# Start-up input loading: per-group semaphores, load order, queue assignment of small inputs, and the waits that follow

A Trainium2 kernel in raw Bass, reviewed for correctness before it was run.

## The reference

~~~python
import numpy as np
import jax
import jax.numpy as jnp
def _softmax(x, axis=-1):
    return jax.nn.softmax(x, axis=axis)
def _gelu(x):
    return jax.nn.gelu(x, approximate=True)
def _silu(x):
    return jax.nn.silu(x)
def _sigmoid(x):
    return jax.nn.sigmoid(x)
def _layernorm(x, axis=-1, eps=1e-05):
    m = jnp.mean(x, axis=axis, keepdims=True)
    v = jnp.var(x, axis=axis, keepdims=True)
    return (x - m) / jnp.sqrt(v + eps)
def _scatter_add(tgt, idx, src, axis=0):
    return tgt.at[idx].add(src)
def _segment_sum(src, seg, n):
    return jax.ops.segment_sum(src, seg, n)
kernel_name = 'mk_gps_d1_gnn_r8_0906a6'
def setup_inputs(seed: int=0):
    np.random.seed(seed)
    _w = jnp.asarray
    def _rec_inputs():
        import jax
        import jax.numpy as jnp
        _gk = jax.random.key(seed)
        x = -5.39e-05 + 0.9998 * jax.random.normal(jax.random.fold_in(_gk, 1), (12500, 256), jnp.float32)
        _s = jax.random.randint(jax.random.fold_in(_gk, 2), (100000,), 0, 12500, jnp.int32)
        _d = jax.random.randint(jax.random.fold_in(_gk, 3), (100000,), 0, 12500, jnp.int32)
        _loop = jnp.arange(12500, dtype=jnp.int32)
        src = jnp.concatenate([_s, _d, _loop])
        dst = jnp.concatenate([_d, _s, _loop])
        _o = jnp.argsort(dst, stable=True)
        src = src[_o]
        dst = dst[_o]
        return (x, src, dst)
    x, src, dst = _rec_inputs()
    def _L0_gnn_setup():
        import jax, jax.numpy as jnp
        import numpy as np
        NUM_NODES = 12500
        IN_CH = 256
        HIDDEN = 128
        OUT_CH = 256
        NUM_EDGES = 400000
        def gcn_conv(x, W, b, src, dst, num_nodes):
            h = x @ W
            loop = jnp.arange(num_nodes, dtype=src.dtype)
            s = jnp.concatenate([src, loop])
            d = jnp.concatenate([dst, loop])
            deg = jax.ops.segment_sum(jnp.ones_like(d, dtype=h.dtype), d, num_segments=num_nodes)
            dinv = jnp.where(deg > 0, jax.lax.rsqrt(deg), 0.0)
            norm = dinv[s] * dinv[d]
            msg = h[s] * norm[:, None]
            out = jax.ops.segment_sum(msg, d, num_segments=num_nodes)
            return out + b
        key = jax.random.key(seed)
        k1, k2, k3, k4 = jax.random.split(key, 4)
        edge_index = jax.random.randint(k1, (2, NUM_EDGES), 0, NUM_NODES, dtype=jnp.int64)
        node_features = jax.random.normal(k2, (NUM_NODES, IN_CH), dtype=jnp.float32)
        W1 = jax.random.normal(k3, (IN_CH, HIDDEN), dtype=jnp.float32) * (1.0 / np.sqrt(IN_CH))
        b1 = jnp.zeros((HIDDEN,), dtype=jnp.float32)
        W2 = jax.random.normal(k4, (HIDDEN, OUT_CH), dtype=jnp.float32) * (1.0 / np.sqrt(HIDDEN))
        b2 = jnp.zeros((OUT_CH,), dtype=jnp.float32)
        return {'node_features': node_features, 'W1': W1, 'b1': b1, 'W2': W2, 'b2': b2, 'edge_index': edge_index}
    _L0_gnn_all = _L0_gnn_setup()
    _L0_gnn_in = {k: v for k, v in _L0_gnn_all.items() if k in ('W1', 'b1', 'W2', 'b2')}
    del _L0_gnn_all
    def _L0_mix_setup():
        import jax, jax.numpy as jnp
        import numpy as np
        BN_EPS = 1e-05
        key = jax.random.key(seed)
        ks = jax.random.split(key, 4)
        B, N, D = (8, 1024, 256)
        outD = 256
        s = 1.0 / np.sqrt(D)
        return {'feature': jax.random.normal(ks[0], (B, N, D), dtype=jnp.float32), 'W_qk': jax.random.normal(ks[1], (2, D, D), dtype=jnp.float32) * s, 'b_qk': jnp.zeros((2, D), dtype=jnp.float32), 'W_v': jax.random.normal(ks[2], (D, outD), dtype=jnp.float32) * s, 'b_v': jnp.zeros((outD,), dtype=jnp.float32), 'gamma': jnp.ones((D,), dtype=jnp.float32), 'beta': jnp.zeros((D,), dtype=jnp.float32)}
    _L0_mix_all = _L0_mix_setup()
    _L0_mix_in = {k: v for k, v in _L0_mix_all.items() if k in ('W_qk', 'b_qk', 'W_v', 'b_v', 'gamma', 'beta')}
    del _L0_mix_all
    def _L0_ffn_setup():
        import jax, jax.numpy as jnp
        import numpy as np
        B, S, D = (8, 512, 256)
        H = 4 * D
        CAPACITY = 0.5
        key = jax.random.key(seed)
        ks = jax.random.split(key, 6)
        x = jax.random.normal(ks[0], (B, S, D), dtype=jnp.float32)
        attention_mask = jnp.zeros((B, 1, 1, S), dtype=jnp.float32)
        wr = jax.random.normal(ks[1], (D, 1), dtype=jnp.float32) * 0.02
        br = jnp.zeros((1,), dtype=jnp.float32)
        w1 = jax.random.normal(ks[2], (D, H), dtype=jnp.float32) * 0.02
        b1 = jnp.zeros((H,), dtype=jnp.float32)
        w2 = jax.random.normal(ks[3], (H, D), dtype=jnp.float32) * 0.02
        b2 = jnp.zeros((D,), dtype=jnp.float32)
        return {'x': x, 'attention_mask': attention_mask, 'wr': wr, 'br': br, 'w1': w1, 'b1': b1, 'w2': w2, 'b2': b2}
    _L0_ffn_all = _L0_ffn_setup()
    _L0_ffn_in = {k: v for k, v in _L0_ffn_all.items() if k in ('attention_mask', 'wr', 'br', 'w1', 'b1', 'w2', 'b2')}
    del _L0_ffn_all
    return {'x': x, 'src': src, 'dst': dst, 'L0_gnn_W1': _L0_gnn_in['W1'], 'L0_gnn_b1': _L0_gnn_in['b1'], 'L0_gnn_W2': _L0_gnn_in['W2'], 'L0_gnn_b2': _L0_gnn_in['b2'], 'L0_mix_W_qk': _L0_mix_in['W_qk'], 'L0_mix_b_qk': _L0_mix_in['b_qk'], 'L0_mix_W_v': _L0_mix_in['W_v'], 'L0_mix_b_v': _L0_mix_in['b_v'], 'L0_mix_gamma': _L0_mix_in['gamma'], 'L0_mix_beta': _L0_mix_in['beta'], 'L0_ffn_attention_mask': _L0_ffn_in['attention_mask'], 'L0_ffn_wr': _L0_ffn_in['wr'], 'L0_ffn_br': _L0_ffn_in['br'], 'L0_ffn_w1': _L0_ffn_in['w1'], 'L0_ffn_b1': _L0_ffn_in['b1'], 'L0_ffn_w2': _L0_ffn_in['w2'], 'L0_ffn_b2': _L0_ffn_in['b2']}
def reference(x, src, dst, L0_gnn_W1, L0_gnn_b1, L0_gnn_W2, L0_gnn_b2, L0_mix_W_qk, L0_mix_b_qk, L0_mix_W_v, L0_mix_b_v, L0_mix_gamma, L0_mix_beta, L0_ffn_attention_mask, L0_ffn_wr, L0_ffn_br, L0_ffn_w1, L0_ffn_b1, L0_ffn_w2, L0_ffn_b2):
    import jax
    import jax.numpy as jnp
    def _L0_gnn_ref(node_features, W1, b1, W2, b2, edge_index):
        import jax, jax.numpy as jnp
        import numpy as np
        NUM_NODES = 12500
        IN_CH = 256
        HIDDEN = 128
        OUT_CH = 256
        NUM_EDGES = 400000
        def gcn_conv(x, W, b, src, dst, num_nodes):
            h = x @ W
            loop = jnp.arange(num_nodes, dtype=src.dtype)
            s = jnp.concatenate([src, loop])
            d = jnp.concatenate([dst, loop])
            deg = jax.ops.segment_sum(jnp.ones_like(d, dtype=h.dtype), d, num_segments=num_nodes)
            dinv = jnp.where(deg > 0, jax.lax.rsqrt(deg), 0.0)
            norm = dinv[s] * dinv[d]
            msg = h[s] * norm[:, None]
            out = jax.ops.segment_sum(msg, d, num_segments=num_nodes)
            return out + b
        src, dst = (edge_index[0], edge_index[1])
        x = gcn_conv(node_features, W1, b1, src, dst, NUM_NODES)
        x = jax.nn.relu(x)
        x = gcn_conv(x, W2, b2, src, dst, NUM_NODES)
        return x
    def _L0_mix_ref(feature, W_qk, b_qk, W_v, b_v, gamma, beta):
        import jax, jax.numpy as jnp
        import numpy as np
        BN_EPS = 1e-05
        QK = jnp.einsum('bnd,kde->bkne', feature, W_qk) + b_qk[None, :, None, :]
        value = jnp.einsum('bnd,de->bne', feature, W_v) + b_v
        query = QK[:, 0]
        key = QK[:, 1]
        sm = jax.nn.softmax(key, axis=1)
        lam = jnp.einsum('bnd,bne->bde', sm, value)
        mean = jnp.mean(lam, axis=(0, 2), keepdims=True)
        var = jnp.var(lam, axis=(0, 2), keepdims=True)
        bn = (lam - mean) * jax.lax.rsqrt(var + BN_EPS)
        bn = bn * gamma[None, :, None] + beta[None, :, None]
        return jnp.einsum('bnd,bde->bne', query, bn)
    def _L0_ffn_ref(x, attention_mask, wr, br, w1, b1, w2, b2):
        import jax, jax.numpy as jnp
        import numpy as np
        B, S, D = (8, 512, 256)
        H = 4 * D
        CAPACITY = 0.5
        b, s, d = x.shape
        weights = (jnp.einsum('bsd,do->bso', x, wr) + br)[..., 0]
        k = max(1, int(CAPACITY * s))
        kk = k - 1 if k > 1 else 1
        _, idx = jax.lax.top_k(weights, k)
        sel_idx = idx[:, :kk]
        sel = jnp.take_along_axis(x, sel_idx[:, :, None], axis=1)
        h = jax.nn.gelu(jnp.einsum('bkd,dh->bkh', sel, w1) + b1)
        y = jnp.einsum('bkh,hd->bkd', h, w2) + b2
        w_sel = jnp.take_along_axis(weights, sel_idx, axis=1)
        y = y * w_sel[..., None]
        batch_idx = jnp.arange(b)[:, None]
        processed = jnp.zeros_like(x).at[batch_idx, sel_idx].set(y)
        return processed + x
    edge_index = jnp.stack([src, dst])
    xn = _layernorm(x, axis=-1)
    x = x + _L0_gnn_ref(xn, L0_gnn_W1, L0_gnn_b1, L0_gnn_W2, L0_gnn_b2, edge_index) + _L0_mix_ref(xn[None], L0_mix_W_qk, L0_mix_b_qk, L0_mix_W_v, L0_mix_b_v, L0_mix_gamma, L0_mix_beta)[0]
    x = x + _L0_ffn_ref(_layernorm(x, axis=-1)[None], L0_ffn_attention_mask, L0_ffn_wr, L0_ffn_br, L0_ffn_w1, L0_ffn_b1, L0_ffn_w2, L0_ffn_b2)[0]
    return x
_drawn_inputs = setup_inputs
def setup_inputs(seed=0):
    import zlib
    import numpy as np
    out = dict(_drawn_inputs(seed))
    spreads = {'L0_gnn_b1': (0.0, 0.8),
     'L0_gnn_b2': (0.0, 0.8),
     'L0_mix_b_qk': (0.0, 0.1),
     'L0_mix_b_v': (0.0, 0.1),
     'L0_mix_gamma': (1.0, 0.2),
     'L0_mix_beta': (0.0, 0.1),
     'L0_ffn_b1': (0.0, 0.8),
     'L0_ffn_b2': (0.0, 0.8)}
    factors = {'L0_gnn_W1': 8.0, 'L0_gnn_W2': 7.446, 'L0_ffn_wr': 8.0, 'L0_ffn_w1': 8.0, 'L0_ffn_w2': 8.0}
    for name, (base, spread) in spreads.items():
        noise = np.random.default_rng([zlib.crc32(name.encode()), seed]).standard_normal(out[name].shape)
        drawn = base * np.exp(spread * noise) if base else spread * noise
        out[name] = jnp.asarray(drawn.astype(out[name].dtype))
    for name, factor in factors.items():
        out[name] = (out[name] * factor).astype(out[name].dtype)
    return out
~~~

## The kernel before

This version passed the check below.

Parts that the change does not touch are left out, as marked.

~~~python
import concourse.bass as bass
from concourse import mybir
from contextlib import ExitStack
import math
def gps_layer_kernel(nc, x, src, dst, W1, b1, W2, b2, W_qk, b_qk, W_v, b_v, gamma, beta, attention_mask, wr, br,
                     w1, fb1, w2, fb2, out):
    f32, bf16, i32, i16 = mybir.dt.float32, mybir.dt.bfloat16, mybir.dt.int32, mybir.dt.int16
    ALU, ACT, AX = mybir.AluOpType, mybir.ActivationFunctionType, mybir.AxisListType
    ds = bass.ds
    P = 128
    N, D = x.shape
    F = W1.shape[1]
    HID = w1.shape[1]
    E = src.shape[0]
    TILES = math.ceil(N / P)
    LAST = N - (TILES - 1) * P
    KD, KH = D // P, HID // P
    HALF = 8
    PAIR = 2 * HALF
    PAIRS = 4 * math.ceil(math.ceil(E / (PAIR * P)) / 4)
    WIN = 3
    SUB = 32
    SUBS = P // SUB
    UNIT = 2
    OH_BUFS = 4
    XN_BUFS = 4
    SETS = 4
    ROW = PAIR * P
    CHUNKS = PAIRS * PAIR
    EDGES_IN_LAST = E - (PAIRS - 1) * ROW
    PAD_NODE = TILES * P - 1
    GROUP = 14
    GROUPS = TILES // GROUP
    DEG_GROUPS = 4
    UNITS = PAIRS // UNIT // DEG_GROUPS
    KSEL = max(1, int(0.5 * N)) - 1
    EPS = 1e-5
    assert D == KD * P and F == P and HID == KH * P and GROUPS * GROUP == TILES and PAIRS <= P
    assert DEG_GROUPS * UNITS * UNIT == PAIRS and 1 < DEG_GROUPS < GROUPS - 2
    assert GROUP % XN_BUFS == 2 and 3 < UNITS < GROUP and UNITS % OH_BUFS == 1
    assert 0 < EDGES_IN_LAST <= ROW and PAD_NODE >= N
    ctx = ExitStack()
    with ctx:
        def sb(name, shape, dt=f32):
            return ctx.enter_context(nc.sbuf_tensor(name, shape, dt))
        def sem(name):
            return ctx.enter_context(nc.semaphore(name))
        table = [nc.dram_tensor(f"table{i}", [TILES * P, F], f32).ap() for i in range(2)]
        base_rows = nc.dram_tensor("base_rows", [TILES * P, D], f32).ap()
        xs = sb("xs", [P, TILES, D])
        acc = sb("acc", [P, TILES, F])
        src_idx = sb("src_idx", [P, CHUNKS + 2 * PAIR], i16)
# ... lines 53 to 61 left out
        ctl = sb("ctl", [1, PAIRS + 1, 4], i32)
        gW1 = sb("gW1", [P, KD, F])
        gW2 = sb("gW2", [P, D])
        Pmix = sb("Pmix", [P, KD, D])
        crow = sb("crow", [P, D])
        b1row = sb("b1row", [P, F])
        wrrow = sb("wrrow", [P, D])
        fb2row = sb("fb2row", [P, D])
        fb1col = sb("fb1col", [P, KH])
        brcol = sb("brcol", [P, 1])
        wide = sb("wide", [1, 1], i32)
        epscol = sb("epscol", [P, 1])
        drel = sb("drel", [P, 2, HALF])
        sm = sb("sm", [P, 64])
        ARENA = 12160
# ... lines 77 to 104 left out
        S = carve(2, HALF, P)
# ... lines 106 to 112 left out
        ET = carve(KD, P)
        En = carve(KD, P)
        Gs = carve(KD, D)
        GT = carve(KD, D)
# ... lines 117 to 120 left out
        fw2 = carve(KH, D)
        xnD = gW1[:, :, :].rearrange("p k f -> p (k f)")
        x1 = carve(D)
        ln = carve(D)
        base = carve(D)
        aggs = carve(F)
        H = carve(KH, P)
# ... lines 128 to 133 left out
        BITS = 3
        CAND = (1 << BITS) - 1
        ROUNDS = [(b, min(BITS, 31 - b)) for b in range(0, 31, BITS)][::-1]
# ... lines 137 to 145 left out
        accf = acc[:, :, :].rearrange("p t f -> p (t f)")
        src_rows_i = accf[:, 0:ROW].bitcast(i32)
        src_rows = accf[:, ROW:2 * ROW]
        dst_rows_i = accf[:, 2 * ROW:3 * ROW].bitcast(i32)
        dst_rows = accf[:, 3 * ROW:4 * ROW]
        HG = GROUP // 2
        STEPS = TILES // HG
        acc_slots = TILES * F // (HG * D)
        arena_slots = (ARENA - selection_end) // (HG * D)
        SLOTS = acc_slots + arena_slots
# ... lines 156 to 159 left out
        rng_i = sb("rng_i", [P, 4], i32)
        rrow = accf[0:1, 4 * ROW:4 * ROW + 20 * PAIRS].rearrange("p (r n) -> p r n", r=10)
        low_row = rrow[:, 5, PAIRS:2 * PAIRS]
        low_of = carve(PAIRS, start=ARENA - PAIRS)
# ... lines 164 to 167 left out
        statsA = sb("statsA", [P, GROUP, 6])
        mean2 = sb("mean2", [P, GROUP])
        ssq = sb("ssq", [P, GROUP])
        dif = sb("dif", [P, GROUP])
        bank = [ctx.enter_context(nc.psum_tensor(f"bank{i}", [P, 512], f32)) for i in range(8)]
        visit_sum = [bank[0], bank[1]]
        pT, pK, pE, pG = bank[2], bank[3], bank[4], bank[5]
        pY1, pY = bank[3], bank[4]
        pH = [bank[5], bank[6]]
        pDeg = bank[7]
        s_tail_zero = sem("x_tail_zeroed")
        s_xtail = sem("x_tail_loaded")
        s_x = sem("x_group_loaded")
        s_pad = sem("edge_padding_set")
        s_edges = sem("edges_loaded")
        s_small = sem("small_inputs_loaded")
        s_const = sem("constants_made")
        s_rowsf = sem("edge_rows_as_float")
        s_eT = sem("edges_transposed")
        s_eTe = sem("transposed_edges_evacuated")
        s_rngdone = sem("ranges_ready")
        s_rngT = sem("ranges_transposed")
        s_rcpA = sem("x_reciprocal_chain")
        s_mvA = sem("x_stats_ready")
        s_sdA = sem("x_deviation_ready")
        s_rstd = sem("x_rstd_ready")
        s_xrA = sem("scaled_x_first_pass")
# ... lines 195 to 201 left out
        s_zero = sem("zeros_made")
        s_deg = sem("degrees_summed")
        s_low = sem("first_columns_broadcast")
        s_win = sem("windows_ready")
        s_sq = sem("sqrt_degrees_ready")
        s_scaled = sem("table1_tiles_ready")
        s_tab1 = sem("table1_written")
        s_ctl = sem("control_table_ready")
        s_idx = [sem(f"indices_ready{i}") for i in range(2)]
        s_issue = sem("gathers_issued")
        s_dve = sem("vector_chain")
        s_bn = sem("x_stats_chain")
        s_passed_sp = sem("group_waits_passed")
        s_passed = sem("waits_passed")
        s_free = [sem(f"ring_half_free{i}") for i in range(2)]
        s_gath = [[sem(f"gathered{i}_{h}") for h in range(4)] for i in range(2)]
        s_drel = [[sem(f"relative_dst{i}_{h}") for h in range(2)] for i in range(2)]
        s_S = [[[sem(f"S_ready{i}_{h}_{q}") for q in range(2)] for h in range(2)] for i in range(2)]
        s_Su = [[sem(f"S_half_free{i}_{h}") for h in range(2)] for i in range(2)]
        s_sum = [[sem(f"visit_summed{i}_{h}") for h in range(2)] for i in range(2)]
        s_fl = [[sem(f"visits_added{i}_{h}") for h in range(2)] for i in range(2)]
        s_fin = sem("table2_tile_ready")
        s_fin0 = sem("table2_tile_biased")
        s_tab2 = sem("table2_written")
        s_mxn = sem("mix_xn_ready")
# ... lines 227 to 264 left out
        block = ctx.enter_context(nc.Block())
        x_tiles = x[0:(TILES - 1) * P, :].rearrange("(t p) d -> p t d", p=P)
        base_t = base_rows.rearrange("(t p) d -> p t d", p=P)
        table_t = [t.rearrange("(t p) f -> p t f", p=P) for t in table]
        out_t = out[0:(TILES - 1) * P, :].rearrange("(t p) d -> p t d", p=P)
        def row(ap, n=P):
            return ap.rearrange("(a n) -> a n", a=1).broadcast_to([n, ap.shape[0]])
        def bc(ap, shape):
# ... lines 273 to 283 left out
                lo = within((w >> 16) & 0xFF, 0, TILES - 1)
                hi = within(w >> 24, 1, TILES)
                batches.append((lo, hi, eng.snap(w & 0xFFFF)))
            rel = words[2]
            t0 = within(rel & 0x7F, 0, TILES - 1)
            f0 = eng.snap((rel >> 7) & 1)
            t1 = within((rel >> 8) & 0x7F, 0, TILES - 1)
            f1 = eng.snap((rel >> 15) & 1)
            return batches, (t0, f0), (t1, f1)
        @block.sync
        def _(sp):
            sp.wait_ge(s_pad, 2)
            full = (PAIRS - 1) * ROW
            for rows_i, e in ((dst_rows_i, dst), (src_rows_i, src)):
                sp.dma_start(rows_i[0:PAIRS - 1, :], e[0:full].rearrange("(p e) -> p e", e=ROW)).then_inc(s_edges, 16)
                sp.dma_start(rows_i[PAIRS - 1:PAIRS, 0:EDGES_IN_LAST],
                             e[full:E].rearrange("(a e) -> a e", a=1)).then_inc(s_edges, 16)
            sp.wait_ge(s_tail_zero, 1)
            sp.dma_start(xs[0:LAST, TILES - 1, :], x[(TILES - 1) * P:N, :]).then_inc(s_xtail, 16)
            with sp.Fori(0, GROUPS - 1) as g:
                sp.dma_start(xs[:, ds(g * GROUP, GROUP), :], x_tiles[:, ds(g * GROUP, GROUP), :]).then_inc(s_x, 16)
                sp.wait_ge(s_x, g * 16 + 16)
                sp.sem_inc(s_passed_sp, 1)
            sp.dma_start(xs[:, TILES - GROUP:TILES - 1, :],
                         x_tiles[:, TILES - GROUP:TILES - 1, :]).then_inc(s_x, 16)
            with sp.Fori(0, GROUPS) as g:
                sp.wait_ge(s_scaled, g + 1)
                sp.dma_start(table_t[0][:, ds(g * GROUP, GROUP), :], acc[:, ds(g * GROUP, GROUP), :]).then_inc(s_tab1, 16)
            with sp.Fori(0, TILES) as t:
                sp.wait_ge(s_fin, t + 1)
                sp.dma_start(table_t[1][:, ds(t, 1), :], acc[:, ds(t, 1), :]).then_inc(s_tab2, 16)
            sp.wait_ge(s_mixed, 1)
            sp.dma_start(fw1, w1.rearrange("(k p) h -> p k h", p=P)).then_inc(s_fw, 16)
            sp.dma_start(fw2, w2.rearrange("(k p) d -> p k d", p=P)).then_inc(s_fw, 16)
            sp.sem_inc(s_basew, 16)
            with sp.Fori(0, TILES) as t:
                sp.wait_ge(s_base, t + 1)
# ... lines 321 to 345 left out
        def _(pool):
            pool.memset(dst_rows_i[0:PAIRS, EDGES_IN_LAST:ROW], PAD_NODE).then_inc(s_pad, 1)
            pool.memset(src_rows_i[0:PAIRS, EDGES_IN_LAST:ROW], 0).then_inc(s_pad, 1)
            pool.memset(xs[:, TILES - 1, :], 0.0).then_inc(s_tail_zero, 1)
            pool.memset(ident[:, :], 0.0).then_inc(s_issue, 1)
            pool.wait_ge(s_issue, 1)
# ... lines 352 to 360 left out
            def xn_of_group(g, first):
                pool.wait_ge(s_rstd, g + 1)
                for j in range(0, GROUP, 2):
                    n = g * GROUP + j
                    if not (first and j < XN_BUFS):
                        pool.wait_ge(s_TA, n - (1 if j < 2 else XN_BUFS - 1))
                    pool.tensor_tensor(xnA[:, j % XN_BUFS, :], xs[:, ds(n, 1), :].rearrange("p a d -> p (a d)"),
                                       bc(rstd[:, ds(n, 1)], [P, D]), ALU.mult).then_inc(s_xrA, 1)
                    pool.wait_ge(s_xrA, g * (GROUP // 2) + (j // 2 + 1))
                    pool.tensor_tensor(xnA[:, j % XN_BUFS, :], xnA[:, j % XN_BUFS, :], bc(nmr[:, ds(n, 1)], [P, D]),
                                       ALU.add).then_inc(s_xnA[0], 1)
            xn_of_group(0, True)
            with pool.Fori(1, GROUPS) as g:
                xn_of_group(g, False)
            def gather_layer(layer):
                with pool.Fori(0, PAIRS // SETS) as gg:
                    for i in range(SETS):
                        pool.wait_ge(s_idx[layer], gg * SETS + (i + 1))
                        pool.sem_inc(s_issue, 1)
                        for h in range(2):
                            pool.wait_ge(s_free[layer], gg * (2 * SETS) + (2 * i + h + 1))
                            pool.sem_inc(s_issue, 1)
                            quarter = 2 * (i % 2) + h
                            for k in range(HALF):
                                c = h * HALF + k
                                pool.indirect_dma_start(
                                    ring[:, quarter * HALF + k, :], None, table[layer],
                                    bass.IndirectOffsetOnAxis(ap=idx_now[:, i, c:c + 1], axis=0),
                                ).then_inc(s_gath[layer][quarter], 16)
            pool.wait_ge(s_tab1, 16 * GROUPS)
            gather_layer(0)
            pool.wait_ge(s_tab2, 16 * TILES)
            gather_layer(1)
        @block.scalar
        def _(act):
            act.dma_start(gW1[:, :, :], W1.rearrange("(k p) f -> p k f", p=P)).then_inc(s_small, 16)
            act.dma_start(gW2[:, :], W2).then_inc(s_small, 16)
            act.dma_start(b1row[:, :], row(b1)).then_inc(s_small, 16)
            act.dma_start(crow[:, :], row(b2)).then_inc(s_small, 16)
            act.dma_start(wrrow[:, :], row(wr.rearrange("d o -> (d o)"))).then_inc(s_small, 16)
            act.dma_start(fb2row[:, :], row(fb2)).then_inc(s_small, 16)
            act.dma_start(brcol[:, :], row(br)).then_inc(s_small, 16)
            with nc.allow_non_contiguous_dma("per-partition biases"):
                act.dma_start(fb1col[:, :], fb1.rearrange("(k p) -> p k", p=P)).then_inc(s_small, 16)
                act.dma_start(sm[:, 8:10], gamma.rearrange("(k p) -> p k", p=P)).then_inc(s_small, 16)
                act.dma_start(sm[:, 10:12], beta.rearrange("(k p) -> p k", p=P)).then_inc(s_small, 16)
                act.dma_start(sm[:, 12:14], b_qk[0, :].rearrange("(k p) -> p k", p=P)).then_inc(s_small, 16)
                act.dma_start(sm[:, 14:16], b_qk[1, :].rearrange("(k p) -> p k", p=P)).then_inc(s_small, 16)
            for e in range(2):
                for b in range(PAIR // 4):
                    i = e * (PAIR // 4) + b
                    act.wait_ge(s_eT, i + 1)
                    view = bank[i % 2][:, 0:4 * PAIRS].rearrange("p (c g) -> p g c", g=PAIRS)
                    to = (dst_of if e == 0 else src_idx)[:, 0:CHUNKS].rearrange("p (g c) -> p g c", c=PAIR)
                    act.activation(to[:, :, 4 * b:4 * b + 4], view, ACT.Copy).then_inc(s_eTe, 1)
            def tile_a(g, j, first):
                n = g * GROUP + j
                if not (first and j < XN_BUFS):
                    act.wait_ge(s_TA, n - (1 if j < 2 else XN_BUFS - 1))
                act.activation(xnA[:, j % XN_BUFS, :], xs[:, ds(n, 1), :].rearrange("p a d -> p (a d)"), ACT.Identity,
                               bias=nmr[:, ds(n, 1)], scale=rstd[:, ds(n, 1)]).then_inc(s_xnA[1], 1)
            def tile_b(g, j, first):
# ... lines 423 to 446 left out
                        deviations(g + 1)
            deviations(0)
            group(0, True, False)
            with act.Fori(1, DEG_GROUPS) as g:
                group(g, False, False)
            act.wait_ge(s_deg, 1)
            for j in range(SUBS):
                last = act.activation(dinv[j * SUB:(j + 1) * SUB, :], pDeg[0:SUB, j:SUBS * TILES:SUBS], ACT.Sqrt, bias=1.0)
            last.then_inc(s_sq, 1)
            with act.Fori(DEG_GROUPS, GROUPS - 1) as g:
                group(g, False, False)
            group(GROUPS - 1, False, True)
            act.wait_ge(s_tab1, 16 * GROUPS)
            act.dma_start(Wk, W_qk[1].rearrange("(k p) e -> p k e", p=P)).then_inc(s_mz, 16)
            act.dma_start(Wq, W_qk[0].rearrange("(k p) e -> p k e", p=P)).then_inc(s_mz, 16)
            act.dma_start(Wv, W_v.rearrange("(k p) e -> p k e", p=P)).then_inc(s_mz, 16)
            act.dma_start(bvrow, row(b_v)).then_inc(s_mz, 16)
            def mix(t, n):
                act.wait_ge(s_mG, t + 1)
                act.activation(xn, xs[:, ds(t, 1), :].rearrange("p a d -> p (a d)"), ACT.Identity,
                               bias=nmr[:, ds(t, 1)], scale=rstd[:, ds(t, 1)]).then_inc(s_mxn, 1)
                act.wait_ge(s_mT, t + 1)
                act.activation(xT.rearrange("p k n -> p (k n)"), pT[:, 0:D], ACT.Copy).then_inc(s_mTe, 1)
                act.wait_ge(s_mb, t + 1)
                act.activation(sm[:, 22:24], sm[:, 20:22], ACT.Exp)
# ... lines 472 to 488 left out
            with act.Fori(0, TILES) as t:
                act.activation(xnD, xs[:, ds(t, 1), :].rearrange("p a d -> p (a d)"), ACT.Identity,
                               bias=nmr[:, ds(t, 1)], scale=rstd[:, ds(t, 1)]).then_inc(s_dxn, 1)
                act.wait_ge(s_dT, t + 1)
# ... lines 493 to 497 left out
                for half in range(2):
                    act.wait_ge(s_h, t * 2 + (half + 1))
                    for k in range(half * (KH // 2), (half + 1) * (KH // 2)):
                        last = act.activation(H[:, k, :], pH[half][:, (k % 4) * P:(k % 4 + 1) * P],
                                              ACT.Gelu_apprx_tanh, bias=fb1col[:, k:k + 1])
                    last.then_inc(s_H, 1)
        @block.tensor
        def _(pe):
            pe.wait_ge(s_const, 4)
            for e in range(2):
                pe.wait_ge(s_rowsf, e + 1)
                rows = (dst_rows, src_rows)[e]
                for b in range(PAIR // 4):
                    i = e * (PAIR // 4) + b
# ... lines 512 to 514 left out
                        k = 4 * b + c
                        last = nc.tensor.transpose(bank[i % 2][:, c * PAIRS:(c + 1) * PAIRS],
                                                   rows[0:PAIRS, k * P:(k + 1) * P], ident[0:PAIRS, 0:PAIRS])
                    last.then_inc(s_eT, 1)
            pe.wait_ge(s_rngdone, 1)
            for i in range(4):
                last = nc.tensor.transpose(bank[6][0:1, i * P:i * P + PAIRS], rng[0:PAIRS, i:i + 1],
                                           ident[0:PAIRS, 0:PAIRS])
            last.then_inc(s_rngT, 1)
            pe.wait_ge(s_zero, 1)
            nc.tensor.matmul(bank[6][:, 0:PAIRS], ones_row, low_row, start=True, stop=True)\
              .then_inc(s_low, 1)
            pe.wait_ge(s_small, 16 * 12)
            def transposes_a(g, j, first):
                n = g * GROUP + j
                pe.wait_ge(s_xnA[j % 2], g * (GROUP // 2) + (j // 2 + 1))
                if not (first and j < 2):
                    pe.wait_ge(s_TAe, n - 1)
                for k in range(KD):
                    last = nc.tensor.transpose(bank[2 + j % 2][:, k * P:(k + 1) * P],
                                               xnA[:, j % XN_BUFS, k * P:(k + 1) * P], ident[:, :])
                last.then_inc(s_TA, 1)
            def h1_a(g, j, first):
                n = g * GROUP + j
                pe.wait_ge(s_TAe, n + 1)
                if not (first and j < 2):
                    pe.wait_ge(s_hAe, n - 1)
                for k in range(KD):
                    last = nc.tensor.matmul(bank[4 + j % 2][:, 0:F], xTA[:, j % 2, k * P:(k + 1) * P], gW1[:, k, :],
                                            start=(k == 0), stop=(k == KD - 1))
                last.then_inc(s_hA, 1)
# ... lines 546 to 584 left out
            with pe.If(span < WIN):
                nc.tensor.matmul(pDeg[0:SUB, 0:SUBS * (TILES + WIN)], zeros_b[:, 0:SUB], zeros_b, start=True, stop=False)
                group(0, True, True)
                with pe.Fori(1, DEG_GROUPS) as g:
                    group(g, False, True)
                nc.tensor.matmul(pDeg[0:SUB, 0:SUBS * (TILES + WIN)], zeros_b[:, 0:SUB], zeros_b, start=False,
                                 stop=True).then_inc(s_deg, 1)
            with pe.Else():
                group(0, True, False)
                with pe.Fori(1, DEG_GROUPS) as g:
                    group(g, False, False)
                degrees_in_full(0, True, False)
# ... lines 597 to 599 left out
                pe.wait_ge(s_ohu, 2 * PAIRS)
                pe.sem_inc(s_deg, 1)
            with pe.Fori(DEG_GROUPS, GROUPS) as g:
                group(g, False, False)
            def visit(layer, batch, gg, quarter, t):
# ... lines 605 to 633 left out
                last.then_inc(s_mK, 1)
            def mix_2(t):
                pe.wait_ge(s_mE, t + 1)
                for k in range(KD):
                    last = nc.tensor.transpose(pE[:, k * P:(k + 1) * P], ET[:, k, :], ident[:, :])
                last.then_inc(s_mET, 1)
            def mix_3(t):
                pe.wait_ge(s_mEe, t + 1)
                for k in range(KD):
                    last = nc.tensor.matmul(pG[:, k * D:(k + 1) * D], En[:, k, :], xn, start=True, stop=True)
                last.then_inc(s_mG, 1)
            pe.wait_ge(s_ctl, 1)
            pe.wait_ge(s_mz, 16 * 4)
            pe.sem_inc(s_mG, 1)
            def pair_of_layer_1(gg, par, mixing):
                g = gg * 2 + par
                (b0, b1), _, _ = read_control(pe, mybir.EngineType.PE, g)
                if mixing:
                    mix_1(g)
                visit(0, b0, gg, 2 * par, b0[0])
                if mixing:
                    mix_keys(g)
                other_visits(0, b0, gg, 2 * par)
                visit(0, b1, gg, 2 * par + 1, b1[0])
                if mixing:
                    mix_2(g)
                other_visits(0, b1, gg, 2 * par + 1)
                if mixing:
                    mix_3(g)
# ... lines 663 to 705 left out
            def ff_mixed(t):
                pe.wait_ge(s_dTe, t + 1)
                nc.tensor.matmul(pY1[:, 0:D], T3[:, 0, :], gW2[:, :], start=True, stop=False)
                for k in range(KD):
                    last = nc.tensor.matmul(pY1[:, 0:D], T3[:, k + 1, :], Pmix[:, k, :], start=False,
# ... lines 711 to 732 left out
            with pe.Fori(0, PAIRS // 2) as gg:
                for par in range(2):
                    g = gg * 2 + par
                    (b0, b1), (t0, f0), (t1, f1) = read_control(pe, mybir.EngineType.PE, g)
                    visit(1, b0, gg, 2 * par, b0[0])
                    with pe.If(f1 > 0):
# ... lines 739 to 742 left out
                    with pe.If(f0 > 0):
                        ff_mixed(t0)
                    visit(1, b1, gg, 2 * par + 1, b1[0])
                    with pe.If(f0 > 0):
                        ff_2(t0)
                    other_visits(1, b1, gg, 2 * par + 1)
                    with pe.If(f0 > 0):
                        ff_hidden(t0)
# ... lines 751 to 762 left out
            pe.wait_ge(s_part, 2 + len(ROUNDS))
            nc.tensor.matmul(bank[2][:, 0:TILES], ones_m, eq, start=True, stop=True)
            nc.tensor.matmul(bank[3][:, 0:TILES], lower, eq, start=True, stop=True)
            nc.tensor.matmul(bank[4][:, 0:1], ones_m, sm[:, 51:52], start=True, stop=True).then_inc(s_cnt, 1)
        @block.vector
        def _(dve):
            steps = [0]
            def link(ins):
                steps[0] += 1
                ins.then_inc(s_dve, 1)
                dve.wait_ge(s_dve, steps[0])
            dve.memset(epscol[:, :], EPS)
            dve.wait_ge(s_edges, 16 * 4)
            dve.tensor_copy(dst_rows[0:PAIRS, :], dst_rows_i[0:PAIRS, :]).then_inc(s_rowsf, 1)
            dve.wait_ge(s_rowsf, 1)
            dve.tensor_copy(src_rows[0:PAIRS, :], src_rows_i[0:PAIRS, :]).then_inc(s_rowsf, 1)
            halves = dst_rows[0:PAIRS, :].rearrange("p (h e) -> p h e", h=2)
            dve.tensor_reduce(rng[0:PAIRS, 0:2], halves, AX.X, ALU.min)
            link(dve.tensor_reduce(rng[0:PAIRS, 2:4], halves, AX.X, ALU.max))
            link(dve.tensor_copy(rng_i[0:PAIRS, :], rng[0:PAIRS, :]))
            link(dve.tensor_scalar(rng_i[0:PAIRS, :], rng_i[0:PAIRS, :], 7, None, ALU.arith_shift_right))
            dve.tensor_copy(rng[0:PAIRS, :], rng_i[0:PAIRS, :]).then_inc(s_rngdone, 1)
            dve.wait_ge(s_xtail, 16)
            def stats_of_group(g):
                dve.wait_ge(s_x, g * 16 + 16)
                for j in range(GROUP):
                    last = dve.bn_stats(statsA[:, j, :],
                                        xs[:, ds(g * GROUP + j, 1), :].rearrange("p a d -> p (a d)"))
                last.then_inc(s_bn, 1)
                dve.wait_ge(s_bn, g * 3 + 1)
                me, se, mo, so = (statsA[:, :, i] for i in (1, 2, 4, 5))
                dve.tensor_tensor(mean2[:, :], me, mo, ALU.add)
                dve.tensor_tensor(ssq[:, :], se, so, ALU.add)
                dve.tensor_tensor(dif[:, :], me, mo, ALU.subtract).then_inc(s_bn, 1)
                dve.wait_ge(s_bn, g * 3 + 2)
                dve.scalar_tensor_tensor(dif[:, :], dif[:, :], float(D) / 4, dif[:, :], ALU.mult, ALU.mult)\
                   .then_inc(s_bn, 1)
# ... lines 800 to 824 left out
            most_r, span_r = rrow[:, 6, PAIRS:2 * PAIRS], rrow[:, 7, PAIRS:2 * PAIRS]
            dve.tensor_tensor(m_r, lo2[:, :, 0], lo2[:, :, 1], ALU.min)
            link(dve.tensor_tensor(most_r, hi2[:, :, 0], hi2[:, :, 1], ALU.max))
            link(dve.tensor_scalar(low_row, m_r, float(SUBS), None, ALU.mult))
            dve.sem_inc(s_zero, 1)
            low2 = low_row.rearrange("p (u k) -> p u k", k=UNIT)
            dve.scalar_tensor_tensor(cols_row, low2[:, :, 1], 65536.0, low2[:, :, 0], ALU.mult, ALU.add)
            link(dve.tensor_tensor(span_r, most_r, m_r, ALU.subtract))
            link(dve.tensor_reduce(sm[0:1, 60:61], span_r, AX.X, ALU.max))
            link(dve.tensor_copy(wide[:, :], sm[0:1, 60:61]))
            dve.sem_inc(s_win, 1)
            scales_of_group(0)
            dve.wait_ge(s_eTe, 4)
# ... lines 838 to 873 left out
            def control_table():
                link(dve.memset(one_r, 1.0))
                link(dve.scalar_tensor_tensor(cnt_r, hi_r, 1.0, lo_r, ALU.add, ALU.subtract))
                for h in range(2):
                    of_h = [r.rearrange("p (g h) -> p g h", h=2)[:, :, h] for r in (vin_r, cnt_r, zero_r)]
                    link(dve.tensor_tensor_scan(of_h[0], of_h[1], of_h[2], 0.0, ALU.add, ALU.add))
                link(dve.tensor_tensor_scan(done_r[:, ::-1], m_r[:, ::-1], m_r[:, ::-1], 1e9, ALU.min, ALU.min))
                link(dve.memset(rel_r, 0.0))
                link(dve.memset(ctl[:, :, :], 0))
                link(dve.tensor_tensor_scan(rel_r[:, 2:PAIRS + 2], one_r, done_r, 0.0, ALU.add, ALU.min))
                link(dve.memset(flag_r, 0.0))
                link(dve.tensor_tensor(flag_r[:, 0:PAIRS + 1], rel_r[:, 1:PAIRS + 2], rel_r[:, 0:PAIRS + 1], ALU.subtract))
# ... lines 886 to 891 left out
                link(dve.tensor_tensor(wi, wi, hi_i, ALU.bitwise_or))
                tmp_r = rrow[:, 3, 0:PAIRS + 2]
                done_w = rrow[:, 1, 0:PAIRS + 1]
                link(dve.scalar_tensor_tensor(tmp_r, flag_r, 128.0, rel_r, ALU.mult, ALU.add))
                link(dve.scalar_tensor_tensor(done_w, tmp_r[:, 0:PAIRS + 1], 256.0, tmp_r[:, 1:PAIRS + 2], ALU.mult,
                                              ALU.add))
                dve.tensor_copy(ctl[:, :, 2:3].rearrange("p g a -> p (g a)"), done_w).then_inc(s_ctl, 1)
            span = dve.value_load(wide[0:1, 0:1], min_val=0, max_val=TILES)
            links_before = steps[0]
            with dve.If(span < WIN):
                group(0, True)
                control_table()
                with dve.Fori(1, DEG_GROUPS) as g:
                    group(g, False)
            with dve.Else():
                steps[0] = links_before
                control_table()
                with dve.Fori(1, DEG_GROUPS + 1) as g:
                    stats_of_group(g)
                    scales_of_group(g)
                in_full(0, True)
                with dve.Fori(1, PAIRS) as gg:
                    in_full(gg, False)
            def scale(g):
                gs = slice(g * GROUP, (g + 1) * GROUP)
                dve.wait_ge(s_hAe, (g + 1) * GROUP)
                dve.tensor_tensor(acc[:, gs, :], acc[:, gs, :],
                                  bc(dinv[:, gs].rearrange("p (t a) -> p t a", a=1), [P, GROUP, F]),
                                  ALU.mult).then_inc(s_scaled, 1)
            stats_of_group(DEG_GROUPS + 1)
            dve.wait_ge(s_sq, 1)
            link(dve.reciprocal(dinv[:, :], dinv[:, :]))
            scaled = 0
            for g in range(DEG_GROUPS + 1, GROUPS):
                if g > DEG_GROUPS + 1:
                    stats_of_group(g)
                scale(scaled)
                scaled += 1
                scales_of_group(g)
            for g in range(scaled, GROUPS):
                scale(g)
            dve.wait_ge(s_eTe, 8)
            dve.tensor_copy(idx_now[:, 0:2, :], src_idx[:, 0:2 * PAIR].rearrange("p (a c) -> p a c", a=2))\
               .then_inc(s_idx[0], 2)
            dve.memset(sm[:, 16:18], -3.0e38)
            dve.memset(sm[:, 18:20], 0.0)
            link(dve.memset(Gs, 0.0))
            dve.wait_ge(s_tab1, 16 * GROUPS)
            for layer in range(2):
                for h in range(2):
                    dve.sem_inc(s_Su[layer][h], TILES + 1)
                    dve.sem_inc(s_fl[layer][h], TILES + 1)
                    for started in (s_S[layer][h][0], s_S[layer][h][1], s_sum[layer][h], s_drel[layer][h]):
                        dve.sem_inc(started, TILES)
                dve.sem_inc(s_free[layer], 4)
            def build(layer, batch, g, h, t):
                v = batch[2] + t
                dve.tensor_scalar(drel[:, h, :], dst_of[:, ds(g * PAIR + h * HALF, HALF)], tile_base[:, ds(t, 1)],
                                  None, ALU.subtract).then_inc(s_drel[layer][h], 1)
                dve.wait_ge(s_drel[layer][h], v + 1)
# ... lines 952 to 965 left out
            def other_visits(layer, batch, g, h):
# ... lines 967 to 971 left out
                dve.wait_ge(s_fl[layer][h], batch[2] + hi + 1)
                dve.sem_inc(s_free[layer], 1)
            def next_indices(layer, g):
                dve.tensor_copy(idx_now[:, ds((g + 2) % SETS, 1), :].rearrange("p a c -> p (a c)"),
                                src_idx[:, ds(g * PAIR + 2 * PAIR, PAIR)]).then_inc(s_idx[layer], 1)
            def finish_layer_1(t):
                a = acc[:, ds(t, 1), :].rearrange("p a f -> p (a f)")
                di = dinv[:, ds(t, 1)]
                dve.scalar_tensor_tensor(a, a, di, b1row[:, :], ALU.mult, ALU.add).then_inc(s_fin0, 1)
                dve.wait_ge(s_fin0, t + 1)
                dve.tensor_scalar(a, a, 0.0, di, ALU.max, ALU.mult).then_inc(s_fin, 1)
            def mix_1(t, n):
# ... lines 984 to 995 left out
                step(dve.tensor_copy(sm[:, 16:18], sm[:, 30:32]))
                dve.sem_inc(s_mb, 1)
            def mix_3(t):
                dve.wait_ge(s_mE, t + 1)
# ... lines 1000 to 1007 left out
            def pair_of_layer_1(g, n, before):
                (b0, b1), (t0, f0), _ = read_control(dve, mybir.EngineType.DVE, g)
                next_indices(0, g)
                build(0, b0, g, 0, b0[0])
                build(0, b1, g, 1, b1[0])
                with dve.If(f0 > 0):
                    finish_layer_1(t0)
# ... lines 1015 to 1018 left out
                if n is not None:
                    mix_1(g, n)
                add(0, b1, 1, b1[0])
                other_visits(0, b1, g, 1)
            pair_of_layer_1(0, P, None)
            with dve.Fori(1, TILES - 1) as g:
# ... lines 1025 to 1039 left out
            for c in range(KD):
# ... lines 1041 to 1043 left out
                link(dve.tensor_copy(sm[:, 32 + c:33 + c], mv[:, 1:2]))
            dve.sem_inc(s_m3, 1)
            with dve.Fori(TILES, TILES + 1) as g:
                pair_of_layer_1(g, None, None)
# ... lines 1048 to 1059 left out
            dve.wait_ge(s_m2, 4)
            dve.tensor_tensor(crow[:, :], crow[:, :], pT[:, 0:D], ALU.add).then_inc(s_mixed, 1)
            with dve.Fori(TILES + 2, PAIRS) as g:
                pair_of_layer_1(g, None, None)
# ... lines 1064 to 1069 left out
            class Chain:
                PER = 7
# ... lines 1072 to 1078 left out
            def ff_1(t, ch):
                ch.step(t, dve.tensor_scalar(aggs, acc[:, ds(t, 1), :].rearrange("p a f -> p (a f)"), dinv[:, ds(t, 1)],
                                             None, ALU.mult))
                dve.sem_inc(s_aggs, 1)
                ch.step(t, dve.tensor_tensor(x1, xs[:, ds(t, 1), :].rearrange("p a f -> p (a f)"), crow[:, :],
                                             ALU.add))
# ... lines 1085 to 1104 left out
            def ff_3(t):
                rows = xs[:, ds(t, 1), :].rearrange("p a f -> p (a f)")
                dve.wait_ge(s_y, t + 1)
                dve.tensor_tensor(rows, pY[:, 0:D], fb2row[:, :], ALU.add).then_inc(s_yb, 1)
                dve.wait_ge(s_yb, t + 1)
                dve.tensor_scalar(rows, rows, sm[:, 43:44], None, ALU.mult).then_inc(s_wd, 1)
# ... lines 1111 to 1208 left out
_INS = ['x', 'src', 'dst', 'L0_gnn_W1', 'L0_gnn_b1', 'L0_gnn_W2', 'L0_gnn_b2', 'L0_mix_W_qk', 'L0_mix_b_qk',
        'L0_mix_W_v', 'L0_mix_b_v', 'L0_mix_gamma', 'L0_mix_beta', 'L0_ffn_attention_mask', 'L0_ffn_wr', 'L0_ffn_br',
        'L0_ffn_w1', 'L0_ffn_b1', 'L0_ffn_w2', 'L0_ffn_b2']
_OUTS = [((12500, 256), 'float32')]
def kernel(**inputs):
# ... lines 1214 to 1219 left out
    for name in _INS:
        a = _np.ascontiguousarray(inputs[name])
        arrays[f"in_{name}_dram"] = a
        args.append(nc.dram_tensor(f"in_{name}_dram", a.shape, _mybir.dt.from_np(a.dtype), kind="ExternalInput").ap())
    for i, (shape, dtype) in enumerate(_OUTS):
        dt = _mybir.dt.from_np(_np.dtype(dtype))
        args.append(nc.dram_tensor(f"out_{i}_dram", shape, dt, kind="ExternalOutput").ap())
# ... lines 1227 to 1231 left out
~~~

## The change

The change shortens the kernel's start by letting useful work begin before all inputs have landed. Destination edges are loaded and reduced first, then the first group of x, then the source edges. All seven x groups are issued without waiting, each on its own semaphore. The small weights and biases move to the end of the sync queue, so the matmuls of the first phase wait for W1 alone, and the engines that use the other inputs wait for them just before the graph aggregation. Edge rows are split at a multiple of 16 partitions so that the bulk transfer spreads over all DMA engines.

~~~diff
--- before.py
+++ after.py
@@ -176,11 +176,13 @@
         pH = [bank[5], bank[6]]
         pDeg = bank[7]
         s_tail_zero = sem("x_tail_zeroed")
         s_xtail = sem("x_tail_loaded")
-        s_x = sem("x_group_loaded")
+        s_x = [sem(f"x_group_loaded{g}") for g in range(GROUPS)]
         s_pad = sem("edge_padding_set")
-        s_edges = sem("edges_loaded")
+        s_dst = sem("dst_rows_loaded")
+        s_src = sem("src_rows_loaded")
+        s_w1 = sem("W1_loaded")
         s_small = sem("small_inputs_loaded")
         s_const = sem("constants_made")
         s_rowsf = sem("edge_rows_as_float")
         s_eT = sem("edges_transposed")
@@ -210,9 +212,8 @@
         s_idx = [sem(f"indices_ready{i}") for i in range(2)]
         s_issue = sem("gathers_issued")
         s_dve = sem("vector_chain")
         s_bn = sem("x_stats_chain")
-        s_passed_sp = sem("group_waits_passed")
         s_passed = sem("waits_passed")
         s_free = [sem(f"ring_half_free{i}") for i in range(2)]
         s_gath = [[sem(f"gathered{i}_{h}") for h in range(4)] for i in range(2)]
         s_drel = [[sem(f"relative_dst{i}_{h}") for h in range(2)] for i in range(2)]
@@ -292,21 +293,38 @@
             return batches, (t0, f0), (t1, f1)
         @block.sync
         def _(sp):
             sp.wait_ge(s_pad, 2)
+            whole = (PAIRS - 1) // 16 * 16
             full = (PAIRS - 1) * ROW
-            for rows_i, e in ((dst_rows_i, dst), (src_rows_i, src)):
-                sp.dma_start(rows_i[0:PAIRS - 1, :], e[0:full].rearrange("(p e) -> p e", e=ROW)).then_inc(s_edges, 16)
+            def load_edges(rows_i, e, landed):
+                sp.dma_start(rows_i[0:whole, :], e[0:whole * ROW].rearrange("(p e) -> p e", e=ROW)).then_inc(landed, 16)
+                sp.dma_start(rows_i[whole:PAIRS - 1, :],
+                             e[whole * ROW:full].rearrange("(p e) -> p e", e=ROW)).then_inc(landed, 16)
                 sp.dma_start(rows_i[PAIRS - 1:PAIRS, 0:EDGES_IN_LAST],
-                             e[full:E].rearrange("(a e) -> a e", a=1)).then_inc(s_edges, 16)
+                             e[full:E].rearrange("(a e) -> a e", a=1)).then_inc(landed, 16)
+            def load_x(g):
+                tiles = slice(g * GROUP, min((g + 1) * GROUP, TILES - 1))
+                sp.dma_start(xs[:, tiles, :], x_tiles[:, tiles, :]).then_inc(s_x[g], 16)
+            load_edges(dst_rows_i, dst, s_dst)
+            load_x(0)
+            load_edges(src_rows_i, src, s_src)
+            for g in range(1, GROUPS):
+                load_x(g)
             sp.wait_ge(s_tail_zero, 1)
             sp.dma_start(xs[0:LAST, TILES - 1, :], x[(TILES - 1) * P:N, :]).then_inc(s_xtail, 16)
-            with sp.Fori(0, GROUPS - 1) as g:
-                sp.dma_start(xs[:, ds(g * GROUP, GROUP), :], x_tiles[:, ds(g * GROUP, GROUP), :]).then_inc(s_x, 16)
-                sp.wait_ge(s_x, g * 16 + 16)
-                sp.sem_inc(s_passed_sp, 1)
-            sp.dma_start(xs[:, TILES - GROUP:TILES - 1, :],
-                         x_tiles[:, TILES - GROUP:TILES - 1, :]).then_inc(s_x, 16)
+            sp.dma_start(gW2[:, :], W2).then_inc(s_small, 16)
+            sp.dma_start(b1row[:, :], row(b1)).then_inc(s_small, 16)
+            sp.dma_start(crow[:, :], row(b2)).then_inc(s_small, 16)
+            sp.dma_start(wrrow[:, :], row(wr.rearrange("d o -> (d o)"))).then_inc(s_small, 16)
+            sp.dma_start(fb2row[:, :], row(fb2)).then_inc(s_small, 16)
+            sp.dma_start(brcol[:, :], row(br)).then_inc(s_small, 16)
+            with nc.allow_non_contiguous_dma("per-partition biases"):
+                sp.dma_start(fb1col[:, :], fb1.rearrange("(k p) -> p k", p=P)).then_inc(s_small, 16)
+                sp.dma_start(sm[:, 8:10], gamma.rearrange("(k p) -> p k", p=P)).then_inc(s_small, 16)
+                sp.dma_start(sm[:, 10:12], beta.rearrange("(k p) -> p k", p=P)).then_inc(s_small, 16)
+                sp.dma_start(sm[:, 12:14], b_qk[0, :].rearrange("(k p) -> p k", p=P)).then_inc(s_small, 16)
+                sp.dma_start(sm[:, 14:16], b_qk[1, :].rearrange("(k p) -> p k", p=P)).then_inc(s_small, 16)
             with sp.Fori(0, GROUPS) as g:
                 sp.wait_ge(s_scaled, g + 1)
                 sp.dma_start(table_t[0][:, ds(g * GROUP, GROUP), :], acc[:, ds(g * GROUP, GROUP), :]).then_inc(s_tab1, 16)
             with sp.Fori(0, TILES) as t:
@@ -392,21 +410,9 @@
             pool.wait_ge(s_tab2, 16 * TILES)
             gather_layer(1)
         @block.scalar
         def _(act):
-            act.dma_start(gW1[:, :, :], W1.rearrange("(k p) f -> p k f", p=P)).then_inc(s_small, 16)
-            act.dma_start(gW2[:, :], W2).then_inc(s_small, 16)
-            act.dma_start(b1row[:, :], row(b1)).then_inc(s_small, 16)
-            act.dma_start(crow[:, :], row(b2)).then_inc(s_small, 16)
-            act.dma_start(wrrow[:, :], row(wr.rearrange("d o -> (d o)"))).then_inc(s_small, 16)
-            act.dma_start(fb2row[:, :], row(fb2)).then_inc(s_small, 16)
-            act.dma_start(brcol[:, :], row(br)).then_inc(s_small, 16)
-            with nc.allow_non_contiguous_dma("per-partition biases"):
-                act.dma_start(fb1col[:, :], fb1.rearrange("(k p) -> p k", p=P)).then_inc(s_small, 16)
-                act.dma_start(sm[:, 8:10], gamma.rearrange("(k p) -> p k", p=P)).then_inc(s_small, 16)
-                act.dma_start(sm[:, 10:12], beta.rearrange("(k p) -> p k", p=P)).then_inc(s_small, 16)
-                act.dma_start(sm[:, 12:14], b_qk[0, :].rearrange("(k p) -> p k", p=P)).then_inc(s_small, 16)
-                act.dma_start(sm[:, 14:16], b_qk[1, :].rearrange("(k p) -> p k", p=P)).then_inc(s_small, 16)
+            act.dma_start(gW1[:, :, :], W1.rearrange("(k p) f -> p k f", p=P)).then_inc(s_w1, 16)
             for e in range(2):
                 for b in range(PAIR // 4):
                     i = e * (PAIR // 4) + b
                     act.wait_ge(s_eT, i + 1)
@@ -455,8 +461,9 @@
             last.then_inc(s_sq, 1)
             with act.Fori(DEG_GROUPS, GROUPS - 1) as g:
                 group(g, False, False)
             group(GROUPS - 1, False, True)
+            act.wait_ge(s_small, 16 * 11)
             act.wait_ge(s_tab1, 16 * GROUPS)
             act.dma_start(Wk, W_qk[1].rearrange("(k p) e -> p k e", p=P)).then_inc(s_mz, 16)
             act.dma_start(Wq, W_qk[0].rearrange("(k p) e -> p k e", p=P)).then_inc(s_mz, 16)
             act.dma_start(Wv, W_v.rearrange("(k p) e -> p k e", p=P)).then_inc(s_mz, 16)
@@ -523,9 +530,9 @@
             last.then_inc(s_rngT, 1)
             pe.wait_ge(s_zero, 1)
             nc.tensor.matmul(bank[6][:, 0:PAIRS], ones_row, low_row, start=True, stop=True)\
               .then_inc(s_low, 1)
-            pe.wait_ge(s_small, 16 * 12)
+            pe.wait_ge(s_w1, 16)
             def transposes_a(g, j, first):
                 n = g * GROUP + j
                 pe.wait_ge(s_xnA[j % 2], g * (GROUP // 2) + (j // 2 + 1))
                 if not (first and j < 2):
@@ -642,8 +649,9 @@
                 for k in range(KD):
                     last = nc.tensor.matmul(pG[:, k * D:(k + 1) * D], En[:, k, :], xn, start=True, stop=True)
                 last.then_inc(s_mG, 1)
             pe.wait_ge(s_ctl, 1)
+            pe.wait_ge(s_small, 16 * 11)
             pe.wait_ge(s_mz, 16 * 4)
             pe.sem_inc(s_mG, 1)
             def pair_of_layer_1(gg, par, mixing):
                 g = gg * 2 + par
@@ -771,21 +779,23 @@
                 steps[0] += 1
                 ins.then_inc(s_dve, 1)
                 dve.wait_ge(s_dve, steps[0])
             dve.memset(epscol[:, :], EPS)
-            dve.wait_ge(s_edges, 16 * 4)
+            dve.wait_ge(s_dst, 16 * 3)
             dve.tensor_copy(dst_rows[0:PAIRS, :], dst_rows_i[0:PAIRS, :]).then_inc(s_rowsf, 1)
             dve.wait_ge(s_rowsf, 1)
-            dve.tensor_copy(src_rows[0:PAIRS, :], src_rows_i[0:PAIRS, :]).then_inc(s_rowsf, 1)
             halves = dst_rows[0:PAIRS, :].rearrange("p (h e) -> p h e", h=2)
             dve.tensor_reduce(rng[0:PAIRS, 0:2], halves, AX.X, ALU.min)
             link(dve.tensor_reduce(rng[0:PAIRS, 2:4], halves, AX.X, ALU.max))
             link(dve.tensor_copy(rng_i[0:PAIRS, :], rng[0:PAIRS, :]))
             link(dve.tensor_scalar(rng_i[0:PAIRS, :], rng_i[0:PAIRS, :], 7, None, ALU.arith_shift_right))
             dve.tensor_copy(rng[0:PAIRS, :], rng_i[0:PAIRS, :]).then_inc(s_rngdone, 1)
-            dve.wait_ge(s_xtail, 16)
+            dve.wait_ge(s_src, 16 * 3)
+            dve.tensor_copy(src_rows[0:PAIRS, :], src_rows_i[0:PAIRS, :]).then_inc(s_rowsf, 1)
             def stats_of_group(g):
-                dve.wait_ge(s_x, g * 16 + 16)
+                dve.wait_ge(s_x[g], 16)
+                if g == GROUPS - 1:
+                    dve.wait_ge(s_xtail, 16)
                 for j in range(GROUP):
                     last = dve.bn_stats(statsA[:, j, :],
                                         xs[:, ds(g * GROUP + j, 1), :].rearrange("p a d -> p (a d)"))
                 last.then_inc(s_bn, 1)
@@ -900,14 +910,14 @@
             links_before = steps[0]
             with dve.If(span < WIN):
                 group(0, True)
                 control_table()
-                with dve.Fori(1, DEG_GROUPS) as g:
+                for g in range(1, DEG_GROUPS):
                     group(g, False)
             with dve.Else():
                 steps[0] = links_before
                 control_table()
-                with dve.Fori(1, DEG_GROUPS + 1) as g:
+                for g in range(1, DEG_GROUPS + 1):
                     stats_of_group(g)
                     scales_of_group(g)
                 in_full(0, True)
                 with dve.Fori(1, PAIRS) as gg:
@@ -935,8 +945,9 @@
                .then_inc(s_idx[0], 2)
             dve.memset(sm[:, 16:18], -3.0e38)
             dve.memset(sm[:, 18:20], 0.0)
             link(dve.memset(Gs, 0.0))
+            dve.wait_ge(s_small, 16 * 11)
             dve.wait_ge(s_tab1, 16 * GROUPS)
             for layer in range(2):
                 for h in range(2):
                     dve.sem_inc(s_Su[layer][h], TILES + 1)
~~~

## The check

The check is the build for the chip, then a run in the instruction-level simulator with its race detector on. The run must end, and the outputs must be finite and agree with the reference within bounds. The ways it can end:

A. it passes
B. a data race: two accesses to the same memory (SBUF, PSUM or DRAM) that nothing orders, a PSUM bank conflict among them
C. a semaphore race: a wait that different increments can meet, or an increment or clear that is not ordered with a wait and can change what the wait sees
D. deadlock or hang: instructions wait on each other for ever, whether the build finds the cycle, the simulator stops, or the run times out
E. NaN or inf turns up in an output or on the way
F. wrong values: finite, but they differ from the reference by more than the check allows
G. a read of memory that was never written or still holds another tile's data, or an access out of bounds
H. the build refuses the kernel: no space, an operand or instruction that the hardware rules do not allow, or a check of the builder such as low-precision accumulation
I. the chip stops the program with an error

## The review, before the run

Constants: TILES = 98, LAST = 84, E = 212500, PAIRS = 104, ROW = 2048, EDGES_IN_LAST = 1556, GROUPS = 7, DEG_GROUPS = 4.

**Edge loads.** `whole` = 103 // 16 * 16 = 96.
- The three transfers cover rows 0–95, 96–102, and row 103 columns 0–1555. That is every row once, and the source ranges match.
- Each list puts 48 on its own semaphore, and DVE waits for `16 * 3`. Only the full total meets that wait. The Trainium skill's DMA page says that two transfers in flight sharing a semaphore make intermediate counts meaningless; none is used here.
- The padding memsets precede both lists through `sp.wait_ge(s_pad, 2)`.

**Reordered conversion.**
- `s_rowsf` reaches 1 after the dst copy and 2 after the src copy, which matches `pe.wait_ge(s_rowsf, e + 1)`.
- The src copy now follows `s_rngdone`. PE needs `s_rowsf` 2 before it looks at `s_rngdone`, and DVE reaches the src copy without waiting on PE, so there is no cycle.
- The edge staging lives in `acc`, which ACT later overwrites with h. Source staging is tiles 0–31. The chain src DMA → `s_src` → DVE copy → `s_rowsf` → PE transpose → `s_eT` → ACT still precedes the first h evacuation.
- The range reductions of `dst_rows` precede `s_rstd` in DVE order, before ACT overwrites tiles 48–63.

**x loads.**
- `load_x` covers 14 tiles for g = 0..5 and tiles 84–96 for g = 6. Tile 97 comes from the tail DMA after `s_tail_zero`. All destinations are disjoint.
- One DMA per `s_x[g]` removes any ambiguity between groups, so the old wait inside the sync loop is not needed.
- `s_xtail` is now awaited only at `g == GROUPS - 1`. Tile 97 is member 13 of group 6, so that is its first reader. As for the group's x, ACT and Pool read it only after `s_rstd` of that group. The Pool memset reaches DVE through the same chain.

**Python lists indexed by g.**
- `s_x[g]` needs a Python integer. Both DVE loops that called `stats_of_group` from a `Fori` (directly, or probably through `group`) are unrolled.
- The branches cover groups 1–4, and the code after them covers 5 and 6. Group 0 is already static.
- `link` counts must agree between If and Else. `stats_of_group` uses `s_bn` with `g * 3`. The old `Fori` bodies could not have used `link` consistently, so unrolling leaves `steps` unchanged.

**Small inputs.**
- SP issues 6 + 5 = 11 DMAs on `s_small`. All three waits use `16 * 11`, and W1 has `s_w1`.
- The only shown reader in the first phase is `h1_a` on `gW1`, behind `pe.wait_ge(s_w1, 16)`.
- DVE readers (`b1row`, `crow`, `fb2row`) come after its new wait.
- ACT readers (`fb1col`) come after ACT's wait, and PE's `gW2` comes after PE's wait. Pool shows no reader.
- SP issues these before its `s_scaled` loop, so the waits cannot hang.
- Early DVE writes to `sm[0:1, 60:61]` and `sm[:, 16:20]` do not touch DMA columns 8–15.
- `xnD` reuses `gW1` only after PE's matmuls, which already follow the W1 DMA.

**Resources.** Semaphores grow by 7 (six for x, one for the edge split, one for W1, less `s_passed_sp`). A count of the shown declarations, estimating the hidden ones, gives about 147 against the 256 on the core that the Trainium skill's overview lists, of which some are reserved. PSUM use is unchanged, and no arithmetic changes.

**Least trust.** The delayed `s_small` wait on ACT and DVE, since a hidden early reader of those tensors would now be unordered. The shown first-phase code uses only `epscol`, `rstd`, `nmr`, `dinv` and W1, and nothing in GCN layer 1 needs a bias before aggregation. Second is a hidden use of a removed name or of `s_x` with a register.

Chances: A 86%, B 5%, C 2%, D 2%, E 0.5%, F 1%, G 1%, H 2%, I 0.5%.

Forecast: A

## The result

The version passed the check. It also gave the right result on a Trainium2 chip.

## Why

Both versions passed, so the evidence is two passing checks, one chip run of the new version and the printed code. No run removed a single guard. Every slip named below was not run.

**Seven x loads in flight.** The old sync loop waited for each group before issuing the next, so one shared semaphore could count groups. The new code issues all seven without a wait. This is sound because each has its own counter: `.then_inc(s_x[g], 16)` with `dve.wait_ge(s_x[g], 16)`. One DMA feeds each counter, so 16 means that this group has landed. With the old shared counter and `g * 16 + 16`, parts of later groups could have filled the count for an earlier one.

**The edge lists.** Three transfers feed each counter, and the wait is `16 * 3`, the whole total. Rows 0–95, 96–102 and 103 cover the 104 rows once. The padding memsets come first through `sp.wait_ge(s_pad, 2)`. Leaving the wait at `16 * 2` would have allowed reads of rows still in flight.

**The delayed source conversion.** Its staging takes tiles 0–31 of `acc`, which later hold layer-1 results. The order is `s_src`, the DVE copy, `s_rowsf` at 2, PE's source transposes, `s_eT`, then the last four of ACT's eight edge copies. Those copies come before ACT's group work in its program. Before the copy, DVE waits only for DMAs and for its own results, so no cycle forms through PE or ACT.

Suppose the copy stood after `dve.wait_ge(s_eTe, 8)`. DVE would not even reach that line: by the earlier `dve.wait_ge(s_sq, 1)` at the latest it would wait for ACT, which would still be held in its edge copies. Those need the source transposes, and PE would be held at `pe.wait_ge(s_rowsf, e + 1)` for the copy standing later in DVE's own program. That is a deadlock.

**Tile 97.** Pool's memset reaches the tail DMA through `s_tail_zero`, and the DMA reaches DVE through `s_xtail`. The wait sits under `if g == GROUPS - 1`. Group 6 covers tiles 84–97, so the wait stands before the first statistics that read tile 97. In `xn_of_group` Pool reads x of a group after `pool.wait_ge(s_rstd, g + 1)`.

**Small inputs.** The old PE wait `16 * 12` stood before the first matmuls of x. Now `pe.wait_ge(s_w1, 16)` covers `gW1`, and PE, ACT and DVE each wait for `16 * 11` before aggregation. SP issues exactly 11 such DMAs (six plus five). A wait left at `16 * 12` would never be met, because W1 no longer adds to `s_small`.

SP issues them before its loop on `s_scaled`. Had they stood after the loop on `s_fin`, DVE's wait on `s_small` would precede its `finish_layer_1` calls, and SP would sit in that loop waiting for those calls: another hang.

**Unrolled loops.** `s_x` is a Python list, so `g` must be a Python integer. Both DVE loops became `for g in range(...)`. In the Else branch `stats_of_group` runs for groups 1–4, then 5 and 6 follow. The counts `g * 3 + 1` and `g * 3 + 2` are absolute, so unrolling does not change them.

**Not settled.** The body of DVE's `group` and several readers lie in lines left out. That they keep the same counts, and that no early reader of a small input is among them, rests on the pass. The runs also do not say which of the new waits on `s_small` are needed.

## On a chip

A simulator pass leaves open how the many DMAs now in flight really interleave, since by the Trainium skill's "DMA: Bandwidth & Descriptors" page their engines finish independently and only a full count shows that data has landed. Here the waits ask for full counts, which rests on the code, and the reported chip run gave the right result; that run does not cover every timing.

## The review in hindsight

The forecast of A was right. The deciding step was to count each counter against every DMA that feeds it: 48 for each edge list, 16 for each x group, 11 small inputs against three waits of `16 * 11`. Together with that, it followed the source staging from DMA through PE to ACT before the `acc` space is used again. It also put the least trust in the right kind of place, the delayed `s_small` waits, where an early reader in lines left out could have lost its ordering.

No real flaw decided anything. One step is less firm than it sounds: "ACT and Pool read it only after `s_rstd` of that group" is printed for Pool, while no matching wait of ACT is printed; it would have to lie in lines left out.

## What to carry to other kernels

When loads that used to be issued one at a time are all put in flight, give each its own semaphore, or wait for the full total of all the DMAs that share one. When a broad early wait is replaced by narrower or later ones, recount the increments and list the readers on every engine, since the old wait may have covered several of them. When a conversion is moved later, trace its staging space to the next writer, and check that nothing its own engine waits for earlier depends on it.
